# A change to a kernel

A Trainium2 kernel in raw Bass. Each change is traced through the code before it is run; then its result is given, and at the end why.

## The inputs

The reference program's inputs, by name, type and shape:

~~~text
x: float32 [32, 96, 48, 48]
L0_conv_in_proj_w: float32 [96, 96]
L0_conv_in_proj_b: float32 [96]
L0_conv_skip_w: float32 [1, 1, 5]
L0_conv_skip_b: float32 [1]
L0_conv_conv2d_w: float32 [96, 1, 3, 3]
L0_conv_conv2d_b: float32 [96]
L0_conv_local_w: float32 [96, 1, 3, 3]
L0_conv_local_b: float32 [96]
L0_conv_bn_gamma: float32 [96]
L0_conv_bn_beta: float32 [96]
L0_conv_x_proj_w: float32 [2, 38, 96]
L0_conv_dt_projs_w: float32 [2, 96, 6]
L0_conv_dt_projs_b: float32 [2, 96]
L0_conv_A_logs: float32 [192, 16]
L0_conv_Ds: float32 [192]
L0_conv_norm_gamma: float32 [96]
L0_conv_norm_beta: float32 [96]
L0_conv_out_proj_w: float32 [96, 96]
L0_conv_out_proj_b: float32 [96]
L0_ffn_W1: float32 [384, 96]
L0_ffn_b1: float32 [384]
L0_ffn_W2: float32 [96, 384]
L0_ffn_b2: float32 [96]
L1_conv_weight: float32 [96, 96, 3, 3]
L1_conv_bias: float32 [96]
L1_conv_offset_w: float32 [18, 96, 3, 3]
L1_conv_offset_b: float32 [18]
L1_conv_mask_w: float32 [9, 96, 3, 3]
L1_conv_mask_b: float32 [9]
L1_ffn_W1: float32 [384, 96]
L1_ffn_b1: float32 [384]
L1_ffn_W2: float32 [96, 384]
L1_ffn_b2: float32 [96]
~~~

## The kernel

This version passes the check below. Parts that the changes do not touch are left out, as marked.

~~~python
import numpy as np
import concourse.bass as bass
from concourse import mybir
from contextlib import ExitStack
F32 = mybir.dt.float32
BF16 = mybir.dt.bfloat16
F16 = mybir.dt.float16
FP8 = mybir.dt.float8e5
I32 = mybir.dt.int32
ALU = mybir.AluOpType
ACT = mybir.ActivationFunctionType
AX = mybir.AxisListType
IMAGES, C, H, W = 32, 96, 48, 48
L = H * W
PH, PW = H + 2, W + 2
CH = 8 * W
NCH = L // CH
P = 128
NT = L // P
K, N, DTR = 2, 16, 6
SC = 2 * CH
NSC = L // SC
HID = 4 * C
NHID = HID // P
TAPS = 9
CENTRE = (H // 2) * W + W // 2
STEPS = K * NSC * N
MAGIC = 1.5 * 2.0 ** 23
LOG_MAX = 78.28
GRING = 4
CORNERS = 4
def shape_constants():
    c = {}
    c["ident"] = np.eye(P, dtype=np.float32)
    c["centring"] = (np.eye(C) - 1.0 / C).astype(np.float32)
    c["mean"] = np.full((C, C), 1.0 / C, np.float32)
    c["ones"] = np.ones((P, P), np.float32)
    j, i = np.meshgrid(np.arange(P), np.arange(P), indexing="ij")
    c["before"] = (j < i).astype(np.float32)
    r = np.arange(C)
    pick = (r[:, None] % (2 * N) == np.arange(2 * N)[None, :]).astype(np.float32)
    c["pick"] = np.repeat(pick[:, :, None], C, axis=2).reshape(C, 2 * N * C)
# ... lines 43 to 47 left out
    c["border"] = np.ones((1, PH, PW), np.float32)
# ... lines 49 to 52 left out
def banks(ps, first, parts, n):
    return ps[0:parts, first:first + n // CH, 0:CH]
def halves(ap):
    return ap.rearrange("p (u v) -> p u v", v=CH)
def build_program(nc, I, out, B=IMAGES):
    with ExitStack() as top:
        def sbt(ctx, name, shape, dt=F32):
            return ctx.enter_context(nc.sbuf_tensor(name, shape, dt))
        def sems(ctx, *names):
            got = {n: ctx.enter_context(nc.semaphore(n)) for n in names}
            return got
        ps = top.enter_context(nc.psum_tensor("ps", [P, 8, 512], F32))
        sorted_dram = nc.dram_tensor("sorted_rows", [L, C], F32, kind="Internal").ap()
        yrows_dram = nc.dram_tensor("scan_rows", [L, C], F32, kind="Internal").ap()
        local_dram = nc.dram_tensor("local_all", [B, C, L], F32, kind="Internal").ap()
        mamba_dram = nc.dram_tensor("mamba_all", [B, C, L], F32, kind="Internal").ap()
        tables = [nc.dram_tensor(f"corners_{i}", [PH * PW, CORNERS * C], F32, kind="Internal").ap() for i in range(2)]
        sb = lambda name, shape, dt=F32: sbt(top, name, shape, dt)
        ident = sb("ident", [P, P])
        centring = sb("centring", [C, C])
        mean = sb("mean", [C, C])
# ... lines 74 to 91 stand in the diff
        b2q = [sb(f"b2q{i}", [C, 1]) for i in range(2)]
        b1h = [sb(f"b1h{i}", [P, NHID], FP8) for i in range(2)]
        b2h = [sb(f"b2h{i}", [C, 1], FP8) for i in range(2)]
        zsum = sb("zsum", [C, B])
        gate = sb("gate", [C, B])
# ... lines 97 to 102 stand in the diff
        col = {n: cols[:, i:i + 1] for n, i in COL.items()}
        skip_w = cols[:, 20:25]
        conv_w = cols[:, 30:39]
        local_w = cols[:, 40:49]
        off_b = cols[0:3 * TAPS, 50:51]
        def clear(own, dma_sems):
# ... lines 109 to 132 left out
        with ExitStack() as ctx:
            aug = sbt(ctx, "aug", [C, C + 1])
            scaled = sbt(ctx, "scaled", [C, TAPS, C + 1])
            shifts = sbt(ctx, "shifts", [C, 5, C])
            pickf = sbt(ctx, "pickf", [C, 2 * N, C])
            xp_dt = sbt(ctx, "xp_dt", [DTR, K, C])
            dt_w = sbt(ctx, "dt_w", [DTR, K, C])
            w1f = [sbt(ctx, f"w1f{i}", [C, HID]) for i in range(2)]
            w2f = [sbt(ctx, f"w2f{i}", [P, NHID, C]) for i in range(2)]
            b1f = [sbt(ctx, f"b1f{i}", [P, NHID]) for i in range(2)]
            b2f = [sbt(ctx, f"b2f{i}", [C, 1]) for i in range(2)]
            a_log = sbt(ctx, "a_log", [C, K, N])
            S = sems(top, "w_loaded", "w_scaled", "w_turned", "w_act", "w_dve", "w_dtprod", "w_band", "w_cap")
            loads = [(ident, "ident"), (centring, "centring"), (mean, "mean"), (w_out, "w_out"), (w_bc, "w_bc"),
                     (pickf, "pick"), (aug, "w_in"), (w_def, "w_def"), (w_off, "w_off"), (cols, "cols"),
                     (before, "before"), (ones, "ones"), (shifts, "shifts"), (xp_dt, "xp_dt"), (dt_w, "dt_w"),
# ... lines 149 to 151 left out
            flat = lambda t: t[:] if len(t.shape) == 2 else t[:].rearrange("p a b -> p (a b)")
            with nc.Block() as block:
# ... lines 154 to 158 left out
                def _(pe):
                    pe.wait_ge(S["w_loaded"], 16 * len(loads))
                    pe.wait_ge(S["w_scaled"], 1)
                    for t in range(TAPS):
                        m = pe.transpose(ps[0:C + 1, t // 4, (t % 4) * C:(t % 4 + 1) * C], scaled[:, t, :], ident[0:C, 0:C])
                    m.then_inc(S["w_turned"], 1)
                    for k in range(K):
# ... lines 166 to 168 left out
                def _(act):
                    act.wait_ge(S["w_loaded"], 16 * len(loads))
                    act.wait_ge(S["w_cap"], 1)
                    act.activation(a_neg[:], a_log[:], ACT.Exp).then_inc(S["w_act"], 1)
                    act.wait_ge(S["w_act"], 1)
                    act.mul(a_neg[:], a_neg[:], -1.0)
                    for i in range(2):
                        act.activation(w1q[i][:], w1f[i][:], ACT.Copy, saturate=False)
                        act.activation(w2q[i][:], w2f[i][:], ACT.Copy, saturate=False)
                    act.activation(pick[:], pickf[:], ACT.Copy)
                    act.wait_ge(S["w_turned"], 1)
                    for g in range(3):
                        n = min(4, TAPS - 4 * g)
                        act.activation(w_conv[:, 4 * g:4 * g + n, :],
                                       ps[0:C + 1, g, 0:n * C].rearrange("p (a b) -> p a b", b=C), ACT.Copy)
                    act.wait_ge(S["w_dtprod"], 1)
                    for k in range(K):
                        act.activation(w_dt[:, k, :], ps[0:C, 4 + k, 0:C], ACT.Copy)
                @block.vector
                def _(dve):
# ... lines 189 to 196 left out
                    for t in range(TAPS):
                        dve.tensor_scalar(w_local[:, t, :], ident[0:C, 0:C], local_w[:, t:t + 1], None, ALU.mult)
                    for k in range(5):
                        dve.wait_ge(S["w_band"], k + 1)
                        dve.scalar_tensor_tensor(out=band[:], in0=shifts[:, k, :], scalar=skip_w[:, k:k + 1],
                                                 in1=band[:], op0=ALU.mult, op1=ALU.add).then_inc(S["w_band"], 1)
                    dve.tensor_tensor(col["ds"], col["ds0"], col["ds1"], ALU.add)
# ... lines 204 to 211 left out
        with ExitStack() as loop:
            M = pass_one_memory(sbt, loop)
# ... lines 214 to 225 left out
            weights = dict(ident=ident, centring=centring, mean=mean, ones=ones, before=before, w_conv=w_conv,
                           w_local=w_local, w_bc=w_bc, w_dt=w_dt, pick=pick, col=col, a_neg=a_neg, eps5=eps5,
# ... lines 228 to 240 left out
        with ExitStack() as ctx:
            mv = sbt(ctx, "mv", [C, 2])
            z = sbt(ctx, "z", [C, B])
            top_z = sbt(ctx, "top_z", [C, B])
            ez = sbt(ctx, "ez", [C, B])
            S = sems(top, "m_mv", "m_dev", "m_inv", "m_scale", "m_prod", "m_z", "m_zs", "m_max", "m_diff", "m_exp",
                     "m_sum", "m_mean")
            tmp = sbt(ctx, "tmp_bn", [C, 2])
            with nc.Block() as block:
                @block.vector
                def _(dve):
                    dve.bn_aggr(mv[:], stats[:].rearrange("p a b -> p (a b)")).then_inc(S["m_mv"], 1)
                    dve.tensor_scalar(zsum[:], zsum[:], 1.0 / L, None, ALU.mult).then_inc(S["m_mean"], 1)
# ... lines 254 to 256 left out
                    dve.tensor_tensor(bn_scale[:], tmp[:, 0:1], col["bn_g"], ALU.mult).then_inc(S["m_scale"], 1)
# ... lines 258 to 260 left out
                    dve.tensor_tensor(bn_shift[:], col["bn_b"], tmp[:, 1:2], ALU.subtract)
# ... lines 262 to 270 left out
                def _(act):
                    act.wait_ge(S["m_mv"], 1)
                    act.activation(tmp[:, 0:1], mv[:, 1:2], ACT.Sqrt, bias=eps5[0:C]).then_inc(S["m_dev"], 1)
                    act.wait_ge(S["m_z"], 1)
                    act.activation(z[:], ps[0:C, 0, 0:B], ACT.Identity, bias=col["skip_b"]).then_inc(S["m_zs"], 1)
                    act.wait_ge(S["m_diff"], 1)
                    act.activation(ez[:], z[:], ACT.Exp).then_inc(S["m_exp"], 1)
                @block.tensor
                def _(pe):
# ... lines 280 to 285 stand in the diff
                     "p_xq1", "p_hid", "p_rnd", "p_bias", "p_quant", "p_lin1", "p_yr1", "p_yb1", "p_x2",
# ... lines 287 to 293 stand in the diff
            own = [s for s in S.values() if s not in dma]
            with ExitStack() as ctx:
                Z = sems(top, "z_set", "z_done")
                zero_rows = sbt(ctx, "zero_rows", [PH, CORNERS * C])
                with nc.Block() as block:
                    @block.vector
# ... lines 300 to 313 left out
            weights = dict(ident=ident, centring=centring, mean=mean, eps5=eps5, eps6=eps6, w_out=w_out, gate=gate,
                           bn_scale=bn_scale, bn_shift=bn_shift, col=col, w1q=w1q, w2q=w2q, b1q=b1q, b2q=b2q,
                           w_off=w_off, off_b=off_b, w_def=w_def)
# ... lines 317 to 322 left out
            if B > 2:
                with nc.Fori(0, (B - 2) // 2) as pair:
                    stage(0, 2 * pair, 2 * pair + 1, 2 * pair + 2)
                    stage(1, 2 * pair + 1, 2 * pair + 2, 2 * pair + 3)
# ... lines 327 to 329 left out
FIRST = START * K * NSC
# ... lines 331 to 342 left out
def pass_one_memory(sbt, ctx):
    b = lambda name, shape, dt=F32: sbt(ctx, name, shape, dt)
    return dict(
        x=b("x_in", [C, L]), xn=b("xnp", [P, PH, PW]), xpad=b("xcp", [C, PH, PW]), sim=b("sim", [P, L]),
        rows=b("rows", [P, NT + 1, C]), unit=b("unit", [P, NT + 1, C]), cmp=b("cmp", [P, 2, L], BF16),
# ... lines 348 to 353 left out
        y=b("xs", [C, L]), dt=b("dt", [C, K, L]), dtx=b("dtx", [C, K, L]), bc=b("bc", [C, K, L], BF16),
        work=b("work", [P, 12 + HC, SC]), carry=b("carry", [C, 2, N]))
def pass_one(nc, ps, S, M, Wt, dram, e_image, s_image, o_image):
# ... lines 357 to 359 left out
    BS, BV = 6, 7
    LAG = 3
    col, ident = Wt["col"], Wt["ident"]
# ... lines 363 to 370 left out
    diag = xn[:].rearrange("p a b -> p (a b)")[:, 0:L].rearrange("p (t q) -> p t q", q=P)
    chunk = lambda c: slice(c * CH, (c + 1) * CH)
    def cut(s):
        k, c, n = s // (NSC * N), s // N % NSC, s % N
# ... lines 375 to 385 left out
    with nc.Block() as block:
        @block.sync
        def _(sp):
# ... lines 389 to 407 left out
            if Sc:
                if E:
                    sp.wait_ge(S["e_gather"], 16 * NT)
                for g0, g1 in ((0, 3), (3, GT)):
                    sp.wait_ge(S["s_yrows"], g1)
                    tiles = slice(4 * g0, min(4 * g1, NT))
# ... lines 414 to 417 left out
        def _(pe):
            def scan_start():
                pe.wait_ge(S["s_rows"], 16)
                for g in range(GT):
                    if g >= 2:
                        pe.wait_ge(S["s_xs"], g - 1)
                    for t in range(4 * g, min(4 * g + 4, NT)):
                        m = pe.transpose(ps[0:C, g % 2, (t % 4) * P:(t % 4 + 1) * P], srows[:, t, :], ident[:])
                    m.then_inc(S["s_turned"], 1)
                pe.wait_ge(S["s_xs"], GT)
                for q in range(K * NSC + 1):
                    if q < K * NSC:
                        k, c = q // NSC, q % NSC
                        for w, bank, done in ((Wt["w_bc"], 2 * (q % 2), "s_bc"), (Wt["w_dt"], 4, "s_dt")):
# ... lines 432 to 442 left out
                pe.wait_ge(S["s_lo"], K * NSC)
                pe.wait_ge(S["s_dtx"], K * NSC)
# ... lines 445 to 455 left out
            def add_state(v):
                if paired(v + 1):
                    return
                first = v - 1 if paired(v) else v
# ... lines 460 to 463 left out
                if first % N == 0 and first:
                    pe.wait_ge(S["s_y"], first // N)
# ... lines 466 to 468 left out
                m.then_inc(S["s_added"], v + 1 - first)
            def order(u):
# ... lines 471 to 478 left out
                if c is not None and part == 1:
                    pe.wait_ge(S["o_sq"], c + 1)
                    pe.matmul(ps[0:C, BV, 0:CH], Wt["mean"][:], squares[:], start=True, stop=True).then_inc(S["o_var"], 1)
# ... lines 482 to 569 left out
            if Sc:
                pe.wait_ge(S["s_y"], K * NSC)
# ... lines 572 to 579 left out
        def _(act):
            act.preload_act_table_set("natural_log_exp_and_others")
            steps = [0]
            def scan_start():
                for g in range(GT):
                    act.wait_ge(S["s_turned"], g + 1)
                    n = min(4, NT - 4 * g) * P
                    act.activation(xs[:, g * 4 * P:g * 4 * P + n], ps[0:C, g % 2, 0:n], ACT.Copy).then_inc(S["s_xs"], 1)
                for q in range(K * NSC + 1):
                    if q < K * NSC:
                        k, c = q // NSC, q % NSC
                        act.wait_ge(S["s_bc"], q + 1)
                        act.activation(halves(bc[:, k, c * SC:(c + 1) * SC]), banks(ps, 2 * (q % 2), C, SC),
                                       ACT.Copy).then_inc(S["s_hi"], 1)
# ... lines 594 to 596 left out
                        act.activation(halves(mag[:, q % 2, :]), banks(ps, 4, C, SC), ACT.Abs,
                                       bias=col[f"dt_b{k}"]).then_inc(S["s_abs"], 1)
                        act.wait_ge(S["s_abs"], q + 1)
                        act.activation(mag[:, q % 2, :], mag[:, q % 2, :], ACT.Exp, scale=-1.0).then_inc(S["s_exp"], 1)
                    if q >= 1:
# ... lines 602 to 607 left out
                        act.activation(bc[64:96, k, part], rest[64:96, v % 2, :], ACT.Copy).then_inc(S["s_mid"], 1)
# ... lines 609 to 612 left out
                        act.activation(bc[64:96, k, part], rest[64:96, v % 2, :], ACT.Copy).then_inc(S["s_lo"], 1)
                        if E:
                            end_norm(v)
                act.wait_ge(S["s_dtx"], K * NSC)
            def decays(s):
# ... lines 618 to 620 left out
                act.activation(decay[:, s % 3, :], dt[:, k, c * SC:(c + 1) * SC], ACT.Exp,
                               scale=Wt["a_neg"][:, k, n:n + 1]).then_inc(S["s_decay"], 1)
# ... lines 623 to 625 left out
                act.activation(halves(crep[:, s % 3, :]), banks(ps, 4, C, SC), ACT.Copy).then_inc(S["s_copied"], 1)
            def keep(v):
# ... lines 628 to 630 left out
                act.activation(carry[:, (v // N) % 2, n:n + 1], h[:, v % 3, last:last + 1],
                               ACT.Copy).then_inc(S["s_carried"], 1)
# ... lines 633 to 636 left out
            def order(u):
# ... lines 638 to 651 left out
                if c is not None and part == 0:
                    act.wait_ge(S["o_conv"], c + 1)
                    act.activation(x[:, chunk(c)], ps[0:C, BS + c % 2, 0:CH], ACT.Silu,
                                   bias=col["conv_b"]).then_inc(S["o_silu"], 1)
                g, _ = sub_chunk(u, O_TURN + 1, 1)
                if g is not None:
# ... lines 658 to 660 left out
                    act.activation(rows[:, TPC * g:TPC * (g + 1), :],
                                   ps[:, BS + g % 2, 0:TPC * C].rearrange("p (a b) -> p a b", b=C),
                                   ACT.Copy).then_inc(S["o_rows"], 1)
                if u == O_DIST + 1:
                    act.wait_ge(S["o_centre"], 1)
                    act.activation(rows[:, CEN_TILE, :], ps[:, BS, 0:C], ACT.Copy).then_inc(S["o_rows"], 1)
# ... lines 667 to 675 left out
                if c is not None:
                    act.wait_ge(S["o_rep"], c + 1)
                    act.activation(sim[:, chunk(c)], ps[:, BS, 0:CH], ACT.Copy).then_inc(S["o_sim"], 1)
                c, part = sub_chunk(u, O_LOCAL + TAPS, TAPS)
                if c is not None and part == 0:
# ... lines 681 to 684 left out
                    act.activation(M["local"][:, c % 2, :], ps[0:C, BV, 0:CH], ACT.Identity,
                                   bias=col["local_b"]).then_inc(S["o_local"], 1)
# ... lines 687 to 694 left out
            def end(u):
                g, _ = sub_chunk(u, E_BACK + 1, 1)
                if g is not None:
# ... lines 698 to 700 left out
                    act.activation(M["eout"][:, g % 2, :], ps[0:C, BS + g % 2, 0:CH], ACT.Identity,
                                   bias=col["n_b"], scale=col["n_g"]).then_inc(S["e_out"], 1)
# ... lines 703 to 720 left out
            if Sc:
                keep(STEPS - 1)
                for g in range(GT):
                    act.wait_ge(S["s_yturned"], g + 1)
                    n = min(4, NT - 4 * g)
                    act.activation(srows[:, 4 * g:4 * g + n, :],
                                   ps[:, 2 + g % 2, 0:n * C].rearrange("p (a b) -> p a b", b=C),
                                   ACT.Copy).then_inc(S["s_yrows"], 1)
        @block.vector
        def _(dve):
            def scan_start():
                for q in range(K * NSC + 1):
                    if q < K * NSC:
# ... lines 734 to 742 left out
                        dve.tensor_scalar(halves(rel[:, q % 2, :]), banks(ps, 4, C, SC), col[f"dt_b{k}"],
                                          0.0, ALU.add, ALU.max).then_inc(S["s_relu"], 1)
                        dve.wait_ge(S["s_exp"], q + 1)
                        dve.tensor_scalar(one_e[:, q % 2, :], mag[:, q % 2, :], 1.0, None, ALU.add).then_inc(S["s_one"], 1)
                        dve.wait_ge(S["s_one"], q + 1)
                        dve.scalar_tensor_tensor(out=mag[:, q % 2, :], in0=one_e[:, q % 2, :], scalar=-1.0,
                                                 in1=mag[:, q % 2, :], op0=ALU.add, op1=ALU.subtract).then_inc(S["s_err"], 1)
# ... lines 750 to 762 left out
                dve.wait_ge(S["s_dtx"], K * NSC)
                dve.wait_ge(S["s_lo"], K * NSC)
# ... lines 765 to 771 left out
            def recurrence(v):
# ... lines 773 to 779 left out
                first = 0.0
                if r % NSC:
                    dve.wait_ge(S["s_carried"], v - N + 1)
                    first = carry[:, (r + 1) % 2, n:n + 1]
                dve.tensor_tensor_scan(along(h[:, v % 3, :], k), along(decay[:, v % 3, :], k),
                                       along(drive[:, v % 3, :], k), first, ALU.mult, ALU.add).then_inc(S["s_scanned"], 1)
            def take_sum(r):
                k, c, _ = cut(r * N)
                part = slice(c * SC, (c + 1) * SC)
                dve.wait_ge(S["s_added"], N * (r + 1))
                if k == 0:
                    dve.scalar_tensor_tensor(out=halves(xs[:, part]), in0=halves(xs[:, part]), scalar=col["ds"],
                                             in1=banks(ps, 0, C, SC), op0=ALU.mult, op1=ALU.add).then_inc(S["s_y"], 1)
                else:
                    dve.wait_ge(S["s_y"], r)
                    dve.tensor_tensor(halves(xs[:, part]), halves(xs[:, part]), banks(ps, 0, C, SC),
                                      ALU.add).then_inc(S["s_y"], 1)
# ... lines 797 to 801 left out
            def order(u):
# ... lines 803 to 823 left out
                if u == O_DIST + 2:
                    dve.wait_ge(S["o_rowsq"], 1)
                    dve.tensor_reduce(rlen[:], unit[:], AX.X, ALU.add).then_inc(S["o_len"], 1)
# ... lines 827 to 849 left out
                if c is not None:
# ... lines 851 to 853 left out
                    step(dve.tensor_tensor(diag[:, tiles], sim[:, chunk(c)].rearrange("p (t q) -> p t q", q=P),
                                           ident[:].unsqueeze(1).to_broadcast([P, TPC, P]), ALU.mult))
                    m = dve.tensor_reduce(M["simcol"][:, tiles], diag[:, tiles], AX.X, ALU.add)
# ... lines 857 to 859 left out
                if t is not None:
# ... lines 861 to 866 left out
                    if e < L:
                        dve.tensor_scalar(cmp[:, e:L], sim[:, e:L], s, None, ALU.is_ge)
                    dve.scalar_tensor_tensor(out=tie, in0=sim[:, e - P:e], scalar=s, in1=Wt["before"][:],
# ... lines 870 to 874 left out
                if c is not None and part == 0:
                    dve.wait_ge(S["o_local"], c + 1)
                    dve.bn_stats(Wt["stats"][:, bass.ds(o_image * NCH + c, 1), :].rearrange("p a b -> p (a b)"),
                                 M["local"][:, c % 2, :]).then_inc(S["o_stats"], 1)
            def end_norm(n):
# ... lines 880 to 882 left out
                if n == 0:
                    dve.wait_ge(S["e_gather"], 16 * NT)
                    step(dve.tensor_reduce(mean_y[:], r, AX.X, ALU.add))
# ... lines 886 to 888 left out
                if n == 3:
                    dve.wait_ge(S["e_sq"], 1)
                    step(dve.tensor_reduce(var_y[:], unit[:, 0:NT, :], AX.X, ALU.add))
                    dve.tensor_scalar(var_y[:], var_y[:], 1.0 / C, 1e-5, ALU.mult, ALU.add).then_inc(S["e_var"], 1)
                if n == 5:
# ... lines 894 to 897 left out
                    step(dve.tensor_scalar(root_y[:], root_y[:], -0.5, 1.5, ALU.mult, ALU.add))
# ... lines 899 to 905 left out
            def between(first, last):
                for u in range(first if O else last, last):
# ... lines 908 to 914 left out
            for s in range(STEPS + 1):
                if Sc:
                    if s < STEPS and s >= N + LAG and (s - LAG) % N == 0:
                        take_sum((s - LAG) // N - 1)
# ... lines 919 to 922 left out
                    if s >= 2 and paired(s - 2):
                        v = s - 2
                        dve.wait_ge(S["s_weighted"], v + 1)
                        dve.tensor_tensor(hc[:, v % HC, :], hc[:, v % HC, :], hc[:, (v - 1) % HC, :],
                                          ALU.add).then_inc(S["s_paired"], 1)
                between(FIRST + s, FIRST + s + 1)
            if Sc:
                take_sum(K * NSC - 1)
# ... lines 931 to 939 left out
        def _(pool):
# ... lines 941 to 949 left out
            if Sc:
                pool.wait_ge(S["s_xs"], GT)
                for q in range(K * NSC):
                    k, c = q // NSC, q % NSC
                    part = slice(c * SC, (c + 1) * SC)
                    pool.wait_ge(S["s_relu"], q + 1)
                    pool.wait_ge(S["s_soft"], q + 1)
                    pool.tensor_tensor(dt[:, k, part], rel[:, q % 2, :], mag[:, q % 2, :], ALU.add).then_inc(S["s_sum"], 1)
# ... lines 958 to 983 left out
            if O:
                pool.wait_ge(S["o_scatter"], 16 * NT)
SUBS = 4
TILES = CH // P
PERIOD = SUBS * TILES
# ... lines 989 to 995 stand in the diff
        x2=[b("x2_0", [C, L]), b("x2_1", [C, L])], x_t=b("x_t", [C, L]), local=b("local_t", [C, L]),
        mix=b("mix", [C, L]), wg=b("wg", [C, C]), xn=b("xn2", [C, PH, PW]), xflat=b("xflat", [C, CH]),
        offc=b("offc", [3 * TAPS, CH]), prow=b("prow", [PT, 2, ROWT, C]), offs=b("offs", [P, NT, 3 * TAPS]),
        sq=b("sq", [C, CH]), rs=b("rs", [C, CH]), sq3=b("sq3", [C, CH]), rs3=b("rs3", [C, CH]),
        xq=b("xq", [C, CH], FP8), xq3=b("xq3", [C, CH], FP8),
        h16=b("h16", [P, 2, NHID, CH], F16), r16=b("r16", [P, 2, NHID, CH], F16), hq=b("hq", [P, 2, NHID, CH], FP8),
        y16=b("y16", [C, 2, CH], F16), z16=b("z16", [C, 2, CH], F16),
# ... lines 1003 to 1010 stand in the diff
    table_d, table_c = dram["tables"][parity], dram["tables"][1 - parity]
    BM, BN, BV, BH, BT, BR = 0, 1, 2, 3, 5, 7
    col, ident = Wt["col"], Wt["ident"]
    part = lambda c: slice(c * CH, (c + 1) * CH)
    h16, r16, hq, y16, z16 = M["h16"], M["r16"], M["hq"], M["y16"], M["z16"]
# ... lines 1016 to 1019 left out
    def of_e(p):
        return p - 1 if D and 1 <= p <= NCH else None
    def before_e(p):
        return p - 2 if D and 2 <= p <= NCH + 1 else None
    def last_c(p):
        return p - 1 if Cc and 1 <= p <= NCH else None
    def conv_c(p, u):
        for q, period, first in [(q, q + 2, 6) for q in range(NCH - 1)][:NCH - 2] + [(NCH - 2, NCH, 2), (NCH - 1, NCH, 7)]:
            if Cc and period == p and first <= u < first + 5:
                return q, u - first
# ... lines 1030 to 1036 left out
    def positions(dve):
# ... lines 1038 to 1044 left out
        dve.tensor_tensor(pos[:, 0], offs[:, :, 0:2 * TAPS:2], M["base"][:, 0], ALU.add)
        dve.tensor_tensor(pos[:, 1], offs[:, :, 1:2 * TAPS:2], M["base"][:, 1], ALU.add)
        step(dve.tensor_scalar(sig[:], sig[:], 1.0, None, ALU.add))
        step(dve.tensor_scalar(pos[:], pos[:], -1.0, float(H), ALU.max, ALU.min))
        step(dve.tensor_scalar(fl[:], pos[:], MAGIC, None, ALU.add))
# ... lines 1050 to 1053 left out
        step(dve.scalar_tensor_tensor(out=up[:, 0], in0=fl[:, 0], scalar=float(PW), in1=fl[:, 1],
                                      op0=ALU.mult, op1=ALU.add))
        dve.tensor_scalar(M["idx"][:], up[:, 0], float(PW + 1), None, ALU.add)
        step(dve.tensor_tensor(pos[:], pos[:], fl[:], ALU.subtract))
        dve.tensor_tensor(up[:, 1], pos[:, 0], sig[:], ALU.mult)
        step(dve.tensor_scalar(wlow[:], pos[:], -1.0, 1.0, ALU.mult, ALU.add))
# ... lines 1060 to 1063 left out
    with nc.Block() as block:
        @block.sync
        def _(sp):
# ... lines 1067 to 1086 left out
            if D:
                sp.wait_ge(S["p_y"], NCH)
                sp.dma_start(dram["out"][d_image], M["x3"][:]).then_inc(S["p_out"], 16)
                sp.wait_ge(S["p_out"], 16)
        @block.gpsimd
        def _(pool):
# ... lines 1093 to 1099 stand in the diff
                                                ).then_inc(S[f"p_got{t % GRING}"], 16)
                for g in range(GRING):
# ... lines 1102 to 1124 stand in the diff
                pe.wait_ge(S[ready], count)
                pe.matmul(ps[0:C, bank, 0:CH], Wt["centring"][:], src, start=True, stop=True).then_inc(S["p_ctr" + n], 1)
            def variance(n, c, sq, *before):
                pe.wait_ge(S["p_sq" + n], c + 1)
                for name, count in before:
                    if count > 0:
                        pe.wait_ge(S[name], count)
                pe.matmul(ps[0:C, BV, 0:CH], Wt["mean"][:], sq[:], start=True, stop=True).then_inc(S["p_var" + n], 1)
# ... lines 1133 to 1144 left out
                pe.wait_ge(S["p_quant"], NHID * (i + 1))
                for j in range(NHID):
                    m = pe.matmul(ps[0:C, BV, 0:CH], w2[:, j, :], hq[:, i % 2, j, :], start=(j == 0),
                                  stop=(j == NHID - 1))
                m.then_inc(S[done], 1)
            for p, u in places:
# ... lines 1151 to 1163 stand in the diff
                        pe.wait_ge(S["p_rs2"], d + 1)
                    second("e", f, Wt["w2q"][1], "p_lin3")
                if u == 1 and c is not None:
                    pe.wait_ge(S["p_mix"], c + 1)
                    pe.wait_ge(S["p_gate"], 1)
                    if c >= 1:
# ... lines 1170 to 1172 left out
                if u == 1 and d is not None:
                    pe.wait_ge(S["p_xn"], d + 1)
                    if D and p >= 2:
# ... lines 1176 to 1178 left out
                    for r in range(ROWT):
                        m = pe.transpose(ps[0:PT, BN, r * C:(r + 1) * C], M["xflat"][:, r * PT:(r + 1) * PT],
                                         ident[0:C, 0:C])
                    m.then_inc(S["p_turn"], 1)
                if u == 3 and c is not None:
                    norm("1", "p_x1", c + 1, M["x_t"][:, part(c)], BM)
                if u == 4 and c is not None:
                    variance("1", c, M["sq"], ("p_rs2", c), ("p_yr3", 0 if f is None else f + 1))
                if u in (5, 6) and c is not None:
                    hidden("c", c, M["xq"], Wt["w1q"][0], "p_xq1", u - 5)
                if q is not None and stage < 3:
# ... lines 1190 to 1196 left out
                    for k in range(3 * stage, 3 * stage + 3):
                        m = pe.matmul(ps[0:3 * TAPS, BM, 0:CH], Wt["w_off"][:, k, :],
# ... lines 1199 to 1202 left out
                if q is not None and stage == 4:
# ... lines 1204 to 1209 left out
                    for r in range(TILES):
                        m = pe.transpose(ps[:, BN, 3 * TAPS * r:3 * TAPS * (r + 1)], M["offc"][:, r * P:(r + 1) * P],
                                         ident[0:3 * TAPS, 0:3 * TAPS])
                    m.then_inc(S["p_oturn"], 1)
                if u == 6 and e is not None:
                    if d is not None:
                        pe.wait_ge(S["p_row"], d + 1)
# ... lines 1217 to 1223 stand in the diff
                    pe.wait_ge(S["p_rs1"], c + 1)
                    if e is not None:
                        pe.wait_ge(S["p_rs3"], e + 1)
                    second("c", c, Wt["w2q"][0], "p_lin1")
                if u in (9, 10) and e is not None:
                    hidden("e", e, M["xq3"], Wt["w1q"][1], "p_xq3", u - 9)
                if u == 10 and c is not None:
                    if c >= 2:
                        pe.wait_ge(S["p_offs"], c - 1)
                    norm("2", "p_x2", c + 1, x2c[:, part(c)], BM)
                if u == 11 and c is not None:
                    variance("2", c, M["sq"], ("p_yr1", c + 1))
# ... lines 1236 to 1251 stand in the diff
            def inverse(n, c, rs, eps):
                act.wait_ge(S["p_var" + n], c + 1)
                act.activation(rs[:], ps[0:C, BV, 0:CH], ACT.Ln, bias=eps[0:C]).then_inc(S["p_step"], 1)
                steps[0] += 1
                act.wait_ge(S["p_step"], steps[0])
                act.activation(rs[:], rs[:], ACT.Exp, scale=-0.5).then_inc(S["p_rs" + n], 1)
            def rounded(kind, c, half):
                i = turn[kind, c]
                for j in range(half * NHID // 2, (half + 1) * NHID // 2):
                    act.wait_ge(S["p_hid"], NHID * i + j + 1)
                    act.activation(h16[:, i % 2, j, :], ps[:, BH + (NHID * i + j) % 2, 0:CH],
                                   ACT.Copy).then_inc(S["p_rnd"], 1)
            def quantized(kind, c):
                i = turn[kind, c]
                act.wait_ge(S["p_bias"], i + 1)
                for j in range(NHID):
                    act.activation(hq[:, i % 2, j, :], r16[:, i % 2, j, :], ACT.Copy,
                                   saturate=False).then_inc(S["p_quant"], 1)
            steps = [0]
            for p, u in places:
# ... lines 1272 to 1282 stand in the diff
                if u == 1 and d is not None:
                    act.wait_ge(S["p_xn"], d + 1)
                    act.activation(M["xn"][:, 1 + 8 * d:9 + 8 * d, 1:1 + W],
                                   M["xflat"][:].rearrange("p (r x) -> p r x", x=W), ACT.Copy).then_inc(S["p_pad"], 1)
                if u == 2 and d is not None:
                    act.wait_ge(S["p_turn"], d + 1)
                    if d >= 2:
                        act.wait_ge(S["p_store"], 8 * 16 * (d - 1))
                    act.activation(M["prow"][:, d % 2], ps[0:PT, BN, 0:ROWT * C].rearrange("p (a b) -> p a b", b=C),
                                   ACT.Copy).then_inc(S["p_row"], 1)
                if u == 3 and c is not None:
                    square("1", c, BM, M["sq"])
                if u == 4 and c is not None:
                    inverse("1", c, M["rs"], Wt["eps5"])
                if u in (5, 6) and c is not None:
                    rounded("c", c, u - 5)
                if q is not None and stage == 3:
                    act.wait_ge(S["p_off"], q + 1)
                    act.activation(M["offc"][:], ps[0:3 * TAPS, BM, 0:CH], ACT.Identity,
                                   bias=Wt["off_b"]).then_inc(S["p_offs"], 1)
                if q is not None and stage == 4:
                    act.wait_ge(S["p_oturn"], q + 1)
                    turned = ps[:, BN, 0:TILES * 3 * TAPS].rearrange("p (t o) -> p t o", o=3 * TAPS)
                    tiles = slice(TILES * q, TILES * (q + 1))
                    act.activation(M["offs"][:, tiles, 0:2 * TAPS], turned[:, :, 0:2 * TAPS], ACT.Copy)
                    act.activation(M["sig"][:, tiles, :], turned[:, :, 2 * TAPS:], ACT.Exp,
                                   scale=-1.0).then_inc(S["p_osplit"], 1)
                if u == 6 and e is not None:
                    square("3", e, BN, M["sq3"])
                if u == 7 and e is not None:
                    inverse("3", e, M["rs3"], Wt["eps5"])
                if u == 7 and c is not None:
                    quantized("c", c)
                if u == 8 and c is not None:
                    act.wait_ge(S["p_lin1"], c + 1)
                    act.activation(y16[:, 0, :], ps[0:C, BV, 0:CH], ACT.Copy).then_inc(S["p_yr1"], 1)
# ... lines 1319 to 1324 left out
                if u == 11 and c is not None:
                    inverse("2", c, M["rs"], Wt["eps6"])
            if load is not None:
                act.wait_ge(S["p_load"], 48)
                act.activation(M["local"][:], M["local"][:], ACT.Silu, bias=Wt["bn_shift"][:], scale=Wt["bn_scale"][:])
        @block.vector
        def _(dve):
            def multiply(t, half):
                if half == 0:
                    dve.wait_ge(S[f"p_got{t % GRING}"], 16 * TAPS * (t // GRING + 1))
                k0, k1 = (0, SPLIT) if half == 0 else (SPLIT, TAPS)
# ... lines 1336 to 1358 stand in the diff
            def biased(kind, c, b1):
                i = turn[kind, c]
                dve.wait_ge(S["p_rnd"], NHID * (i + 1))
                if i >= 2:
                    dve.wait_ge(S["p_quant"], NHID * (i - 1))
                for j in range(NHID):
                    m = dve.tensor_scalar(r16[:, i % 2, j, :], h16[:, i % 2, j, :], b1[:, j:j + 1], 0.0,
                                          ALU.add, ALU.max)
                m.then_inc(S["p_bias"], 1)
            def residual(n, c, z, b2, res, dst, bsem, done):
                dve.wait_ge(S["p_yr" + n], c + 1)
                dve.tensor_scalar(z16[:, z, :], y16[:, z, :], b2, None, ALU.add).then_inc(S[bsem], 1)
                dve.wait_ge(S[bsem], c + 1)
                dve.tensor_tensor(dst[:, part(c)], res[:, part(c)], z16[:, z, :], ALU.add).then_inc(S[done], 1)
            if Cc:
                dve.tensor_scalar(M["wg"][:], Wt["w_out"][:], Wt["gate"][:, bass.ds(c_image, 1)], None,
                                  ALU.mult).then_inc(S["p_gate"], 1)
            for p, u in places:
                c, e, f, d = of_c(p), of_e(p), before_e(p), last_c(p)
                t, sub = TILES * p + u // SUBS, u % SUBS
# ... lines 1379 to 1383 left out
                if u == 0 and c is not None:
                    dve.tensor_tensor(M["mix"][:, part(c)], M["mix"][:, part(c)], M["local"][:, part(c)],
                                      ALU.add).then_inc(S["p_mix"], 1)
                if u == 1 and f is not None:
                    residual("3", f, 1, Wt["b2q"][1][:], M["x3"], M["x3"], "p_yb3", "p_y")
                if u == 2 and c is not None:
                    dve.wait_ge(S["p_proj"], c + 1)
                    dve.scalar_tensor_tensor(out=M["x_t"][:, part(c)], in0=ps[0:C, BM, 0:CH], scalar=col["out_b"],
                                             in1=M["x_t"][:, part(c)], op0=ALU.add, op1=ALU.add).then_inc(S["p_x1"], 1)
                if u == 5 and c is not None:
                    normalize("1", c, BM, M["rs"], M["xq"], "p_xq1", saturate=False)
                if u == 7 and c is not None:
                    biased("c", c, Wt["b1q"][0])
                if u == 8 and e is not None:
                    normalize("3", e, BN, M["rs3"], M["xq3"], "p_xq3", saturate=False)
                if u == 9 and c is not None:
# ... lines 1400 to 1415 stand in the diff
    g = {k: np.asarray(v) for k, v in inputs.items()}
    a = {}
    a["x"] = np.ascontiguousarray(g["x"].reshape(-1, C, L))
    z = "L0_conv_"
    a["w_in"] = np.concatenate([g[z + "in_proj_w"], g[z + "in_proj_b"][:, None]], axis=1)
    xp = g[z + "x_proj_w"]
    a["w_bc"] = np.concatenate([np.concatenate([xp[k, DTR:].T] * 3, axis=1) for k in range(K)], axis=1)
    a["xp_dt"] = np.concatenate([xp[k, :DTR] for k in range(K)], axis=1)
    a["dt_w"] = np.concatenate([g[z + "dt_projs_w"][k].T for k in range(K)], axis=1)
    a["a_log"] = g[z + "A_logs"].reshape(K, C, N).transpose(1, 0, 2).reshape(C, K * N)
    a["w_out"] = g[z + "out_proj_w"].T
    a["w_def"] = g["L1_conv_weight"].transpose(1, 2, 3, 0).reshape(C, TAPS * C)
    off = np.concatenate([g["L1_conv_offset_w"], g["L1_conv_mask_w"]], axis=0)
    a["w_off"] = off.transpose(1, 2, 3, 0).reshape(C, TAPS * 3 * TAPS)
    cols = np.zeros((C, 64), np.float32)
    ds = g[z + "Ds"].reshape(K, C)
    for i, v in enumerate([g[z + "conv2d_b"], g[z + "local_b"], g[z + "bn_gamma"], g[z + "bn_beta"],
# ... lines 1433 to 1435 left out
        cols[:, i] = v
    cols[:, 20:25] = np.broadcast_to(g[z + "skip_w"].reshape(1, 5), (C, 5))
    cols[:, 30:39] = g[z + "conv2d_w"].reshape(C, TAPS)
    cols[:, 40:49] = g[z + "local_w"].reshape(C, TAPS)
    cols[0:3 * TAPS, 50] = np.concatenate([g["L1_conv_offset_b"], g["L1_conv_mask_b"]])
    a["cols"] = cols
    for i in range(2):
        f = f"L{i}_ffn_"
# ... lines 1444 to 1449 left out
def kernel(**inputs):
# ... lines 1451 to 1454 left out
    I = {k: nc.dram_tensor(f"in_{k}", v.shape, mybir.dt.from_np(v.dtype), kind="ExternalInput").ap()
         for k, v in arrays.items()}
    out = nc.dram_tensor("out_0", (IMAGES, C, L), F32, kind="ExternalOutput").ap()
# ... lines 1458 to 1460 left out
~~~

## The check

Each version is built for the chip and then run in the instruction-level simulator with its race detector on. The run must end, and the outputs must be finite and agree with the reference within bounds. A version can fail by a data race, a semaphore race, a deadlock, NaN or inf, wrong values, a read of memory that it has not written, or a refusal by the build. The simulator fills memory that was never written with NaN and refuses most reads of bytes that still belong to an earlier tile. The race detector takes semaphore waits and drains, with what follows from them, as order. Queue order serves between TensorE's matmuls and transposes, except in the row-tile case below; on another engine it does not order a compute instruction's write after an earlier compute instruction's read, whatever the distance. It also counts as data races, when nothing orders them, two engines on one PSUM bank and 32-partition quadrant, reads included; two matmuls from different row tiles of one tiling mode into one bank and quadrant; and two Pool instructions in which different Q7 cores both read or both write the same 16 partitions, the cores being counted from each operand's start partition. A wait on an engine's compute instruction covers its earlier compute instructions. Most reads of SBUF or PSUM bytes last written under another tensor's name are refused, padding included.

## Change 1, to the kernel above

~~~diff
--- before.py
+++ after.py
@@ -74,18 +74,10 @@
         eps6 = sb("eps6", [P, 1])
         eps5 = sb("eps5", [P, 1])
         w_out = sb("w_out", [C, C])
-        w_dt = sb("w_dt", [C, K, C])
-        w_bc = sb("w_bc", [C, K, C])
-        pick = sb("pick", [C, 2 * N, C], BF16)
-        w_conv = sb("w_conv", [C + 1, TAPS, C])
-        w_local = sb("w_local", [C, TAPS, C])
         w_def = sb("w_def", [C, TAPS, C])
         w_off = sb("w_off", [C, TAPS, 3 * TAPS])
         cols = sb("cols", [C, 64])
-        a_neg = sb("a_neg", [C, K, N])
         band = sb("band", [C, C])
-        before = sb("before", [P, P])
-        ones = sb("ones", [P, P])
         w1q = [sb(f"w1q{i}", [C, HID], FP8) for i in range(2)]
         w2q = [sb(f"w2q{i}", [P, NHID, C], FP8) for i in range(2)]
         b1q = [sb(f"b1q{i}", [P, NHID]) for i in range(2)]
@@ -97,6 +89,16 @@
         stats = sb("stats", [C, B * NCH, 6])
         bn_scale = sb("bn_scale", [C, 1])
         bn_shift = sb("bn_shift", [C, 1])
+        early = top.enter_context(ExitStack())
+        first = lambda name, shape, dt=F32: sbt(early, name, shape, dt)
+        w_dt = first("w_dt", [C, K, C])
+        w_bc = first("w_bc", [C, K, C])
+        pick = first("pick", [C, 2 * N, C], BF16)
+        w_conv = first("w_conv", [C + 1, TAPS, C])
+        w_local = first("w_local", [C, TAPS, C])
+        a_neg = first("a_neg", [C, K, N])
+        before = first("before", [P, P])
+        ones = first("ones", [P, P])
         COL = {n: i for i, n in enumerate(
             ["conv_b", "local_b", "bn_g", "bn_b", "dt_b0", "dt_b1", "ds0", "ds1", "n_g", "n_b", "out_b", "skip_b",
              "def_b", "ds"])}
@@ -280,6 +282,7 @@
                     pe.wait_ge(S["m_mean"], 1)
                     pe.matmul(ps[0:C, 0, 0:B], band[:], zsum[:], start=True, stop=True).then_inc(S["m_z"], 1)
             nc.all_engine_barrier()
+        early.close()
         with ExitStack() as loop:
             M = pass_two_memory(sbt, loop)
             names = ("p_load", "p_silu", "p_gate", "p_mix", "p_proj", "p_x1", "p_ctr1", "p_sq1", "p_var1", "p_rs1",
@@ -287,7 +290,7 @@
                      "p_ctr2", "p_sq2", "p_var2", "p_rs2", "p_xn", "p_pad", "p_edge", "p_turn", "p_row", "p_store",
                      "p_off", "p_offs", "p_oturn", "p_osplit", "p_step", "p_index",
                      "p_ctr3", "p_sq3", "p_var3", "p_rs3", "p_xq3", "p_lin3", "p_yr3", "p_yb3", "p_y", "p_out",
-                     "p_prod", "p_pair", "p_samp", "p_tturn", "p_cols", "p_conv", "p_x3",
+                     "p_prod", "p_tturn", "p_cols", "p_conv", "p_x3",
                      *[f"p_got{i}" for i in range(GRING)])
             S = sems(loop, *names)
             dma = [S[f"p_got{i}"] for i in range(GRING)]
@@ -989,7 +992,7 @@
 PT = 2 * W
 NPT = L // PT
 ROWT = CH // PT
-SPLIT = 5
+SPLIT = 4
 def pass_two_memory(sbt, ctx):
     b = lambda name, shape, dt=F32: sbt(ctx, name, shape, dt)
     return dict(
@@ -1003,8 +1006,7 @@
         base=b("base", [P, 2, NT, TAPS]), pos=b("pos", [P, 2, NT, TAPS]), fl=b("fl", [P, 2, NT, TAPS]),
         up=b("up", [P, 2, NT, TAPS]), wlow=b("wlow", [P, 2, NT, TAPS]), sig=b("sig", [P, NT, TAPS]),
         idx=b("idx", [P, NT, TAPS], I32), wts=b("wts", [P, NT, TAPS, CORNERS]),
-        G=b("G", [P, GRING, TAPS, CORNERS * C]), pair=b("pair", [P, TAPS, 2 * C]), samp=b("samp", [P, 2, TAPS, C]),
-        cols=b("cols_t", [C, TAPS, P]), x3=b("x3", [C, L]))
+        G=b("G", [P, GRING, TAPS, CORNERS * C]), cols=b("cols_t", [C, 2, TAPS, CH]), x3=b("x3", [C, L]))
 def pass_two(nc, ps, S, M, Wt, dram, parity, d_image, c_image, load):
     D, Cc = d_image is not None, c_image is not None
     x2d, x2c = M["x2"][parity], M["x2"][1 - parity]
@@ -1093,7 +1095,7 @@
             if D:
                 for t in range(NT):
                     if t >= GRING:
-                        pool.wait_ge(S["p_pair"], t - GRING + 1)
+                        pool.wait_ge(S["p_tturn"], 3 * (t - GRING + 1))
                     for k in range(TAPS):
                         pool.indirect_dma_start(M["G"][:, t % GRING, k, :], None, table_d,
                                                 bass.IndirectOffsetOnAxis(M["idx"][:, t, k:k + 1], 0)
@@ -1102,23 +1104,23 @@
                     pool.wait_ge(S[f"p_got{g}"], 16 * TAPS * len(range(g, NT, GRING)))
         @block.tensor
         def _(pe):
-            def turn_samples(v, groups):
-                for g in groups:
-                    n = 3 * v + g
-                    if g == groups[0]:
-                        pe.wait_ge(S["p_samp"], v + 1)
-                    if n >= 2:
-                        pe.wait_ge(S["p_cols"], n - 1)
-                    for k in range(4 * g, min(4 * g + 4, TAPS)):
-                        m = pe.transpose(ps[0:C, BT + n % 2, (k % 4) * P:(k % 4 + 1) * P], M["samp"][:, v % 2, k, :],
-                                         ident[:])
-                    m.then_inc(S["p_tturn"], 1)
-            def convolve(v):
-                pe.wait_ge(S["p_cols"], 3 * v + 3)
-                if v >= 1:
-                    pe.wait_ge(S["p_x3"], v)
+            def turn_samples(v, g):
+                n = 3 * v + g
+                pe.wait_ge(S["p_prod"], 2 * v + min(g, 1) + 1)
+                if n >= 2:
+                    pe.wait_ge(S["p_cols"], n - 1)
+                for k in range(4 * g, min(4 * g + 4, TAPS)):
+                    for q in range(CORNERS):
+                        m = pe.matmul(ps[0:C, BT + n % 2, (k % 4) * P:(k % 4 + 1) * P],
+                                      M["G"][:, v % GRING, k, q * C:(q + 1) * C], ident[:], is_transpose=True,
+                                      start=(q == 0), stop=(q == CORNERS - 1))
+                m.then_inc(S["p_tturn"], 1)
+            def convolve(e):
+                pe.wait_ge(S["p_cols"], 3 * TILES * (e + 1))
+                if e >= 1:
+                    pe.wait_ge(S["p_x3"], e)
                 for k in range(TAPS):
-                    m = pe.matmul(ps[0:C, BR, 0:P], Wt["w_def"][:, k, :], M["cols"][:, k, :],
+                    m = pe.matmul(ps[0:C, BR, 0:CH], Wt["w_def"][:, k, :], M["cols"][:, e % 2, k, :],
                                   start=(k == 0), stop=(k == TAPS - 1))
                 m.then_inc(S["p_conv"], 1)
             def norm(n, ready, count, src, bank):
@@ -1151,13 +1153,10 @@
                 c, e, f, d = of_c(p), of_e(p), before_e(p), last_c(p)
                 q, stage = conv_c(p, u)
                 t, sub = TILES * p + u // SUBS, u % SUBS
-                if D and 1 <= t <= NT:
-                    if sub == 0:
-                        turn_samples(t - 1, (0, 1))
-                    if sub == 1:
-                        turn_samples(t - 1, (2,))
-                    if sub == 3:
-                        convolve(t - 1)
+                if D and 1 <= t <= NT and sub < 3:
+                    turn_samples(t - 1, sub)
+                if e is not None and u == 3:
+                    convolve(e)
                 if u == 0 and f is not None:
                     pe.wait_ge(S["p_rs3"], f + 1)
                     if d is not None:
@@ -1217,7 +1216,7 @@
                         done = NCH - 1 if p == NCH else offsets_before(p)
                         if done:
                             pe.wait_ge(S["p_osplit"], done)
-                    norm("3", "p_x3", TILES * (e + 1), M["x3"][:, part(e)], BN)
+                    norm("3", "p_x3", e + 1, M["x3"][:, part(e)], BN)
                 if u == 7 and e is not None:
                     variance("3", e, M["sq3"], ("p_rs1", 0 if c is None else c + 1), ("p_yr3", e))
                 if u == 8 and c is not None:
@@ -1236,16 +1235,15 @@
         @block.scalar
         def _(act):
             act.preload_act_table_set("natural_log_exp_and_others")
-            def columns(v, groups):
-                for g in groups:
-                    n = 3 * v + g
-                    act.wait_ge(S["p_tturn"], n + 1)
-                    if v >= 1 and g == 0:
-                        act.wait_ge(S["p_conv"], v)
-                    k = min(4, TAPS - 4 * g)
-                    act.activation(M["cols"][:, 4 * g:4 * g + k, :],
-                                   ps[0:C, BT + n % 2, 0:k * P].rearrange("p (a b) -> p a b", b=P),
-                                   ACT.Copy).then_inc(S["p_cols"], 1)
+            def columns(v, g):
+                n, e = 3 * v + g, v // TILES
+                act.wait_ge(S["p_tturn"], n + 1)
+                if e >= 2 and v % TILES == 0 and g == 0:
+                    act.wait_ge(S["p_conv"], e - 1)
+                k = min(4, TAPS - 4 * g)
+                act.activation(M["cols"][:, e % 2, 4 * g:4 * g + k, (v % TILES) * P:(v % TILES + 1) * P],
+                               ps[0:C, BT + n % 2, 0:k * P].rearrange("p (a b) -> p a b", b=P),
+                               ACT.Copy).then_inc(S["p_cols"], 1)
             def square(n, c, bank, sq):
                 act.wait_ge(S["p_ctr" + n], c + 1)
                 act.activation(sq[:], ps[0:C, bank, 0:CH], ACT.Square).then_inc(S["p_sq" + n], 1)
@@ -1272,11 +1270,8 @@
                 c, e, f, d = of_c(p), of_e(p), before_e(p), last_c(p)
                 q, stage = conv_c(p, u)
                 t, sub = TILES * p + u // SUBS, u % SUBS
-                if D and 1 <= t <= NT:
-                    if sub == 0:
-                        columns(t - 1, (0, 1))
-                    if sub == 1:
-                        columns(t - 1, (2,))
+                if D and 1 <= t <= NT and sub < 3:
+                    columns(t - 1, sub)
                 if u == 0 and f is not None:
                     act.wait_ge(S["p_lin3"], f + 1)
                     act.activation(y16[:, 1, :], ps[0:C, BV, 0:CH], ACT.Copy).then_inc(S["p_yr3"], 1)
@@ -1336,23 +1331,10 @@
                 g = M["G"][:, t % GRING, k0:k1].rearrange("p k (q c) -> p (k q) c", c=C)
                 w = M["wts"][:, t, k0:k1].rearrange("p k q -> p (k q)").unsqueeze(2)
                 dve.tensor_tensor(g, g, w.to_broadcast([P, (k1 - k0) * CORNERS, C]), ALU.mult).then_inc(S["p_prod"], 1)
-            def pairs(t):
-                dve.wait_ge(S["p_prod"], 2 * t + 2)
-                if t >= 1:
-                    dve.wait_ge(S["p_samp"], t)
-                g = M["G"][:, t % GRING]
-                dve.tensor_tensor(M["pair"][:], g[:, :, 0:2 * C], g[:, :, 2 * C:], ALU.add).then_inc(S["p_pair"], 1)
-            def samples(t):
-                dve.wait_ge(S["p_pair"], t + 1)
-                if t >= 2:
-                    dve.wait_ge(S["p_tturn"], 3 * (t - 1))
-                dve.tensor_tensor(M["samp"][:, t % 2], M["pair"][:, :, 0:C], M["pair"][:, :, C:],
-                                  ALU.add).then_inc(S["p_samp"], 1)
-            def take(v):
-                s = slice(v * P, (v + 1) * P)
-                dve.wait_ge(S["p_conv"], v + 1)
-                dve.scalar_tensor_tensor(out=M["x3"][:, s], in0=ps[0:C, BR, 0:P], scalar=col["def_b"],
-                                         in1=x2d[:, s], op0=ALU.add, op1=ALU.add).then_inc(S["p_x3"], 1)
+            def take(e):
+                dve.wait_ge(S["p_conv"], e + 1)
+                dve.scalar_tensor_tensor(out=M["x3"][:, part(e)], in0=ps[0:C, BR, 0:CH], scalar=col["def_b"],
+                                         in1=x2d[:, part(e)], op0=ALU.add, op1=ALU.add).then_inc(S["p_x3"], 1)
             def normalize(n, c, bank, rs, dst, done, **cast):
                 dve.wait_ge(S["p_rs" + n], c + 1)
                 dve.tensor_tensor(dst[:], ps[0:C, bank, 0:CH], rs[:], ALU.mult, **cast).then_inc(S[done], 1)
@@ -1400,16 +1382,10 @@
                     residual("1", c, 0, Wt["b2q"][0][:], M["x_t"], x2c, "p_yb1", "p_x2")
                 if u == 11 and e is not None:
                     biased("e", e, Wt["b1q"][1])
-                if D:
-                    if t < NT:
-                        if sub < 2:
-                            multiply(t, sub)
-                        elif sub == 2:
-                            pairs(t)
-                        else:
-                            samples(t)
-                    if sub == 1 and 2 <= t < NT + 2:
-                        take(t - 2)
+                if D and t < NT and sub < 2:
+                    multiply(t, sub)
+                if e is not None and u == 5:
+                    take(e)
             if Cc:
                 positions(dve)
 def lay_out(inputs):
~~~

### Trace

1. The hunks in order.
- Top allocations: `w_dt, w_bc, pick, w_conv, w_local, a_neg, before, ones` leave `top`.
- They reappear after `bn_shift` on a nested stack `early`.
- `early.close()` comes after the middle block's barrier.
- Semaphores `p_pair` and `p_samp` are removed.
- `SPLIT` goes from 5 to 4.
- `pair` and `samp` are removed; `cols_t` becomes [C, 2, TAPS, CH].
- Pool's ring wait becomes `p_tturn >= 3*(t-GRING+1)`.
- PE: the turn sums four corners of `G` into banks 5/6, and `convolve(e)` writes 384 columns of bank 7.
- PE schedule: one group per sub, convolve at u=3, and `norm("3")` counts e+1.
- ACT: `columns(v, g)` fills group g's taps in a third of the columns of one half of a double-buffered `cols`.
- DVE: `pairs` and `samples` go, and `take(e)` moves to u=5.

2. Space and lifetime. Early bytes per partition: 768+768+6144+3456+3456+128+512+512 = 15744. Pass one holds the same total as before. In pass two `cols_t` grows from 4608 to 27648, while `pair` and `samp` give back 6912 each, for a net growth of 9216. The freed 15744 exceeds that, so pass two uses 6528 bytes less than before.
Could an early tensor still be read after the close? The pass-two dictionary names ident, centring, mean, eps, w_out, gate, bn, col, w1q, w2q, b1q, b2q, w_off, off_b and w_def, and all of them stay in `top`. `band` is read by the middle matmul and is also in `top`. `nc.all_engine_barrier()` precedes the close. No printed SBUF allocation in `top` follows `early`; the temporary stacks are closed by then, so the release is in stack order. `top` later exits an already emptied `early`, which does nothing.

3. New bytes under new names. Is every byte of `cols` written before it is read? For e=0, tiles v=0,1,2 write column ranges 0:128, 128:256 and 256:384. Groups g=0,1,2 write taps 0-3, 4-7 and 8. That is the complete [9, 384] of half 0, under the name `cols_t`. Half 1 is filled the same way for e=1. Closed.

4. Operands of the new matmul. The stationary operand is `G[:, slot, k, q*C:(q+1)*C]`, fp32 [128, 96]. The moving operand is `ident[:]`, fp32 [128, 128]. The output is [96, 128] fp32. A group of four taps ends at column 512, exactly one bank. This matches the Trainium skill's tensor-engine page, where a transpose is data.T @ identity.
Does a transpose accumulate? The PSUM page says only 1- and 2-byte transposes never accumulate, and that an fp32 transpose sets the written bits. `G` is fp32. For tap k, q=0 has start and clears the bank's bits, then q=1,2,3 find the bits set on these columns and add. Tap k+1's start clears bits again, but tap k's sum is finished and its data is kept. No two groups are open at once. That an fp32 transpose adds is inferred from that page and not stated outright, so some doubt remains about the builder and the simulator.

5. Products against the turn. `multiply(t, 0)` now covers taps 0-3 and `multiply(t, 1)` taps 4-8. PE waits `p_prod >= 2*v + min(g,1) + 1`. For v=0: g=0 needs 1 and reads taps 0-3; g=1 needs 2 and reads 4-7; g=2 needs 2 and reads 8. For v=17 the values are 35, 36, 36. DVE posts 36 in all. While PE reads taps 0-3, DVE may be writing 4-8, which are disjoint bytes. With SPLIT at 4 the boundary matches.

6. Ring reuse. For t=4 Pool waits `p_tturn >= 3`, so tile 0's three groups have completed their reads of slot 0. Those groups followed both products, which followed the previous gathers through `p_got0`. For t=17 the wait is 42, tile 13's last group. Each `p_got` semaphore therefore has only one tile's increments in flight, and DVE's earlier count was already met. Closed, for the semaphore as well.

7. Banks 5 and 6. With n=3v+g, PE waits `p_cols >= n-1` from n=2. At n=2 this is 1, ACT's read of n=0 from bank 5. At n=53 it is 52, the read of n=51. ACT waits `p_tturn >= n+1` before each read. The two engines are never unordered on one bank.

8. `cols` reuse. `convolve(0)` waits `p_cols >= 9`, and `convolve(5)` waits 54. ACT's first write for e=2 is v=6, g=0 and waits `p_conv >= 1`, conv 0 complete. For e=5 it waits 4, conv 3. Later writes of that chunk follow on ACT after the same wait. RAW and WAR are both closed.

9. Bank 7. The output is 384 fp32, or 1536 bytes. `convolve(e)` waits `p_x3 >= e`, so `take(e-1)` has read the bank. `take(e)` waits `p_conv >= e+1`. Then `norm("3")` waits `p_x3 >= e+1`, and `take(e)` writes all of `part(e)`. The old count of three per chunk is gone from writer and reader alike.

10. Deadlock check. Tile v is turned at t=v+1. The last tile of e=0 is v=2, t=3, hence p=1, u=0,1,2. Convolve comes at p=1, u=3; take on DVE at u=5; norm 3 on PE at u=6. ACT's `columns(2, 2)` is at u=2 and waits only on PE's u=2 group. The next chunk begins at u=4 in the other half. The final chunk uses p=6: v=17 at u=0,1,2, then u=3 and u=5.
Does the gather ring cycle? DVE multiplies tile 4 at p=1, u=4, needing gather 4, which needs tile 0's turn at p=0, u=4..6. That needs products of tile 0 and, at n=2, ACT's read of n=0. No backward edge appears. `columns` for e=2 starts at p=2, u=4, after conv 0 at p=1, u=3.

11. Waits lost with `pairs` and `samples`. Did they protect another DVE write? `positions` rewrites `wts`, which the multiplies read, and queue order does not order a DVE write after a read. `take(5)` waits `p_conv >= 6`, which follows `p_cols` 54, PE's waits and `p_prod` 36, so every multiply has completed. `idx` is safe because DVE has waited on all the gathers. `residual("3")` rereads `x3`: its wait on `p_yr3` descends from `norm("3")` and thus from `p_x3`.
`biased` has its own `p_quant` wait. `norm("3")` overwrites bank 1 after DVE's previous `normalize("3")`, and its wait on the later `take(e)` covers that. Some BM and BN guards are left out and cannot be checked here.

12. Values. The four weighted corners are still added, sequentially in fp32 instead of pairwise. The difference is rounding, though FP8 quantization follows. Bias and residual are applied once per element of `part(e)`.

13. Weighing. No race, cycle or space failure was found. The riskiest new access is the accumulating fp32 transpose of `G`, closed for order by the `p_prod` wait and for sums by the 4-byte dtype and start at q=0. The remaining risk is a transpose rule of the builder or simulator. The forecast is a pass.

Verdict before the run: it passes the check (chance of passing: 83 in 100).

### Result

The version passed the check. It also gave the right result on a Trainium2 chip.

## Why change 1 passed

A near version was refused by the build:

~~~text
AssertionError: ran out of SBUF while allocating tensor x3 (dt.float32[96, 2304]); need 9216B, have 4224B (base=225120, top=229344)
  line 284, in build_program: M = pass_two_memory(sbt, loop)
  line 1006, in pass_two_memory: G=b("G", [P, GRING, TAPS, CORNERS * C]), cols=b("cols_t", [C, 2, TAPS, CH]), x3=b("x3", [C, L]))
  line 994, in <lambda>: b = lambda name, shape, dt=F32: sbt(ctx, name, shape, dt)
  line 60, in sbt: return ctx.enter_context(nc.sbuf_tensor(name, shape, dt))
~~~

From that version to this one:

~~~diff
--- before.py
+++ after.py
@@ -75,16 +75,8 @@
         eps5 = sb("eps5", [P, 1])
         w_out = sb("w_out", [C, C])
-        w_dt = sb("w_dt", [C, K, C])
-        w_bc = sb("w_bc", [C, K, C])
-        pick = sb("pick", [C, 2 * N, C], BF16)
-        w_conv = sb("w_conv", [C + 1, TAPS, C])
-        w_local = sb("w_local", [C, TAPS, C])
         w_def = sb("w_def", [C, TAPS, C])
         w_off = sb("w_off", [C, TAPS, 3 * TAPS])
         cols = sb("cols", [C, 64])
-        a_neg = sb("a_neg", [C, K, N])
         band = sb("band", [C, C])
-        before = sb("before", [P, P])
-        ones = sb("ones", [P, P])
         w1q = [sb(f"w1q{i}", [C, HID], FP8) for i in range(2)]
         w2q = [sb(f"w2q{i}", [P, NHID, C], FP8) for i in range(2)]
@@ -98,4 +90,14 @@
         bn_scale = sb("bn_scale", [C, 1])
         bn_shift = sb("bn_shift", [C, 1])
+        early = top.enter_context(ExitStack())
+        first = lambda name, shape, dt=F32: sbt(early, name, shape, dt)
+        w_dt = first("w_dt", [C, K, C])
+        w_bc = first("w_bc", [C, K, C])
+        pick = first("pick", [C, 2 * N, C], BF16)
+        w_conv = first("w_conv", [C + 1, TAPS, C])
+        w_local = first("w_local", [C, TAPS, C])
+        a_neg = first("a_neg", [C, K, N])
+        before = first("before", [P, P])
+        ones = first("ones", [P, P])
         COL = {n: i for i, n in enumerate(
             ["conv_b", "local_b", "bn_g", "bn_b", "dt_b0", "dt_b1", "ds0", "ds1", "n_g", "n_b", "out_b", "skip_b",
@@ -281,4 +283,5 @@
                     pe.matmul(ps[0:C, 0, 0:B], band[:], zsum[:], start=True, stop=True).then_inc(S["m_z"], 1)
             nc.all_engine_barrier()
+        early.close()
         with ExitStack() as loop:
             M = pass_two_memory(sbt, loop)
~~~

The place where it could most easily break is pass-two SBUF space. `cols_t` goes from 4608 to 27648 bytes per partition, while `pair` and `samp` return 6912 each, so pass two needs 9216 bytes more.

The near version kept the eight pass-one tensors in `top`. Its message gives 4224 bytes left for an `x3` of 9216, which is 4992 short.

The passing version puts `w_dt`, `w_bc`, `pick`, `w_conv`, `w_local`, `a_neg`, `before` and `ones` on `early`, 15744 bytes in all, and runs `early.close()` before `pass_two_memory(sbt, loop)`. By that count 19968 bytes are free at `x3` and 10752 remain after it.

The release is safe because `nc.all_engine_barrier()` stands just before it. The pass-two `weights` name none of the eight, and `band`, which the middle matmul reads, stays in `top`. The deciding rule, that an open context's tensors still occupy SBUF, comes from the code and the message.

The other new risk is the four-corner sum by fp32 `is_transpose=True` matmuls. `start=(q == 0)` opens each tap's sum and the operands are fp32. The PSUM page says that an fp32 transpose sets the written bits, and that those of 1- and 2-byte elements never accumulate. The chip run gave right values.

The trace in hindsight. The forecast was right. Step 2 decided it: 15744 bytes freed against 9216 of net growth, so 6528 fewer in pass two, recounted and correct. With the message it also gives the absolute room, which the step did not form: 4224 bytes were free after `x3` in the kernel before the change, and 10752 are now. Step 4 inferred that an fp32 transpose accumulates; the pass settles this for the build and simulator, and the right result on the chip settles it there for this use. Step 11 leaves some BM and BN guards to left-out lines, and the `wts` write inside `positions` is also unprinted. Step 12's doubt about changed rounding before FP8 is settled within the check's bounds.

To carry over. When a change enlarges a later phase's buffers and frees an earlier phase's tensors, sum the bytes freed against the bytes added, and check that a barrier precedes the close and that no later phase reads the freed tensors.
